# A change to a kernel

A Trainium2 kernel in raw Bass. Each change is traced through the code before it is run; then its result is given, and at the end why.

## The inputs

From the reference program:

~~~python
kernel_name = 'mk_macaron_d2_jaxref_r8_7416b0'
~~~

The reference program's inputs, by name, type and shape:

~~~text
L0_attn_x: float32 [4, 1024, 128]
L0_attn_Wq: float32 [128, 128]
L0_attn_bq: float32 [128]
L0_attn_Wk: float32 [128, 128]
L0_attn_bk: float32 [128]
L0_attn_Wv: float32 [128, 128]
L0_attn_bv: float32 [128]
L0_attn_Wo: float32 [128, 128]
L0_attn_bo: float32 [128]
L0_attn_projection: float32 [16, 32, 8]
L0_ffn_expert_sel: float32 [32, 128]
L0_ffn_keys: float32 [32, 128, 64]
L0_ffn_values: float32 [32, 64, 128]
L1_attn_P_q: float32 [16, 128, 64]
L1_attn_P_k: float32 [16, 128, 64]
L1_attn_P_v: float32 [16, 128, 64]
L1_attn_P_o: float32 [16, 128, 64]
L1_ffn_Wg: float32 [128, 8]
L1_ffn_W1: float32 [8, 128, 512]
L1_ffn_b1: float32 [8, 512]
L1_ffn_W2: float32 [8, 512, 128]
L1_ffn_b2: float32 [8, 128]
~~~

## The kernel

This version passes the check below. Parts that the changes do not touch are left out, as marked.

~~~python
from contextlib import ExitStack
from dataclasses import dataclass
from typing import Callable
import concourse.bass as bass
from concourse import mybir
F32 = mybir.dt.float32
F32R = mybir.dt.float32r
BF16 = mybir.dt.bfloat16
I32 = mybir.dt.int32
U32 = mybir.dt.uint32
ALU = mybir.AluOpType
ACT = mybir.ActivationFunctionType
AX = mybir.AxisListType
P = 128
BATCH, SEQ = 4, 1024
T = BATCH * SEQ
NT = T // P
BT = 4
BLK = BT * P
NB = T // BLK
LN_EPS = 1e-5
E0, F0, TOP0 = 32, 64, 4
# ... lines 23 to 28 left out
E1, F1 = 8, 512
# ... lines 30 to 41 left out
ROWS = E1 * REGION + BLK
# ... lines 43 to 53 left out
def build(nc, I, out):
# ... lines 55 to 66 left out
    xh = sb("xh", [P, T], F32R)
    xl = sb("xl", [P, T], F32R)
# ... lines 69 to 85 left out
    later = sb("later", [P, T], F32, later_mem)
    later_mem.close()
    spare_sets_room = sb("spare_sets_room", [P, T], F32R)
    gate = sb("gate", [P, NT, 32], F32)
    ident = sb("ident", [P, P], F32)
    before = sb("before", [P, P], BF16)
# ... lines 92 to 95 left out
    sel32 = sb("sel32", [P, E0], F32)
# ... lines 97 to 116 left out
    psum = top.enter_context(nc.psum_tensor("psum", [P, 8, BLK], F32))
    def bank(k):
        return psum[:, k, :]
    def tiles(k):
        return psum[:, k, :].rearrange("p (t d) -> p t d", t=BT)
    def blk(i, n=BLK):
        return bass.ds(i * n, n)
# ... lines 124 to 131 left out
    spare_v, spare_p = sb("spare_v", [P, 1], F32), sb("spare_p", [P, 1], F32)
    def apart(e, spare):
        return e.tensor_tensor(spare[:], spare[:], spare[:], ALU.mult)
    LN_STEPS = 15
    def ln_step(e, i, k, step, xn_ready, nt=BT):
# ... lines 137 to 187 left out
    def split_dve(dve, S):
        def low(i):
            dve.wait_ge(S["xh_done"], i + 1)
            dve.tensor_tensor(xl[:, blk(i)], bank(i % 2), xh[:, blk(i)].bitcast(F32), ALU.subtract
                              ).then_inc(S["xl_done"], 1)
# ... lines 193 to 203 left out
    def split_pe(pe, S, beside=None):
# ... lines 205 to 254 left out
    f_dnh, f_dnl, f_dn = wreg[:, 2, :], wreg[:, 3, :], w32[:, 2, :]
# ... lines 256 to 261 left out
    def setup():
# ... lines 263 to 270 left out
        S = {n: sem("op_" + n) for n in names}
# ... lines 272 to 275 left out
        gtok, left = choice_rooms()
# ... lines 277 to 280 left out
        with nc.Block() as block:
# ... lines 282 to 306 left out
            def _(pool):
# ... lines 308 to 352 left out
                def low(i):
                    pool.wait_ge(S["xT_out"], i + 1)
                    pool.wait_ge(S["xh_done"], i + 1)
                    pool.tensor_tensor(xl[:, blk(i)], xT[:, blk(i)], xh[:, blk(i)].bitcast(F32), ALU.subtract)
                def rest_of(k, part, parts):
                    hi, lo, w = weights[k]
                    pool.wait_ge(cast, k + 1)
                    step = w.shape[1] // parts
# ... lines 361 to 373 left out
            def _(pe):
# ... lines 375 to 380 left out
                def logits_of(i):
                    pe.wait_ge(S["xT_out"], i + 1)
                    wait_past(pe, S["gate_in"], i - 1)
                    for t in range(BT):
                        last = pe.matmul(bank(B_L[i % 2])[:, t * E0:(t + 1) * E0], xT[:, blk(i * BT + t, P)], sel32[:],
                                         start=True, stop=True)
                    last.then_inc(S["logit_done"], 1)
                def small_ones():
# ... lines 389 to 399 left out
                    pe.matmul(bank(B_M)[:, BLK // 2:BLK // 2 + E1], mean_of[:], rawG[:], start=True, stop=True).then_inc(tr_done, 1)
# ... lines 401 to 413 left out
                pe.transpose(bank(B_P)[:, 0:E0], rawS[:], ident[0:E0, 0:E0]).then_inc(s_turned, 1)
# ... lines 415 to 426 left out
            def _(act):
                def normalise(i):
                    act.wait_ge(S["set"], i // HALF + 1)
                    wait_past(act, S["xT_done"], i - 1)
                    for t in range(BT):
                        at = i * BT + t
                        last = act.activation(ed[:, i % 2, t, :], x[:, at, :], ACT.Identity, bias=kept_nb[:, at:at + 1],
                                              scale=kept_rs[:, at:at + 1])
                    last.then_inc(S["xn_ready"], 1)
                def copy_xT(i):
                    act.wait_ge(S["xT_done"], i + 1)
                    act.activation(xT[:, blk(i)], bank(B_X[i % 2]), ACT.Copy).then_inc(S["xT_out"], 1)
                    act.activation(xh[:, blk(i)], bank(B_X[i % 2]), ACT.Copy).then_inc(S["xh_done"], 1)
                def squash(i):
                    act.wait_ge(S["logit_done"], i + 1)
                    wait_past(act, S["gate_set"], i - 1)
                    act.activation(gtok[i % 2][:, :, 0:E0], bank(B_L[i % 2])[:, 0:P].rearrange("p (t e) -> p t e", t=BT), ACT.Sigmoid
                                   ).then_inc(S["gate_in"], 1)
                def round_weights(k, load, count):
                    hi, lo, w = weights[k]
                    act.wait_ge(load, 16 * count)
                    act.activation(hi, w, ACT.Copy).then_inc(cast, 1)
                def little_ones():
                    act.wait_ge(wp_done, 2)
                    act.activation(pbd, bank(B_P), ACT.Copy).then_inc(wp_out, 1)
                    act.activation(turned_w, bank(B_W)[:, 0:2 * P], ACT.Copy).then_inc(wp_out, 1)
                    act.activation(b_cols, bcol[:, 1:2].to_broadcast([P, P]), ACT.Copy).then_inc(wp_out, 1)
                    act.wait_ge(tr_done, 1)
                    act.activation(b1c[:], bank(B_M)[:, 0:NF1], ACT.Copy)
                    act.activation(b2c[:], bank(B_M)[:, NF1:NF1 + E1], ACT.Copy).then_inc(a_hi, 1)
                def fold(k):
                    act.wait_ge(folded, k + 1)
                    if k < 2:
                        src = bank((B_V, B_W)[k])
                        act.activation(raw_fold[:, k, :], src, ACT.Copy).then_inc(fold_raw, 1)
                        act.activation((wkp, wqp)[k][:, 0], src, ACT.Copy).then_inc(fold_out, 1)
# ... lines 463 to 472 left out
                act.activation(sel32[:], bank(B_P)[:, 0:E0], ACT.Copy).then_inc(s_set, 1)
# ... lines 474 to 491 left out
            def _(dve):
                n = 0
                def then(ins):
                    nonlocal n
                    n += 1
                    ins.then_inc(S["step"], 1)
                    dve.wait_ge(S["step"], n)
# ... lines 499 to 504 left out
                def choose(k):
                    dve.wait_ge(S["gate_in"], k + 1)
                    choose_gates(dve, k, S, gtok[k % 2], left[k % 2])
                dve.memset(spare_v[:], 0.0).then_inc(zeroed, 1)
                dve.wait_ge(zeroed, 1)
                for a in range(2):
                    last = dve.memset(gtok[a][:, :, E0:], FILL)
                last.then_inc(S["filled"], 1)
                dve.wait_ge(S["filled"], 1)
# ... lines 514 to 521 left out
                for k in range(NB):
                    choose(k)
                    if k == 6:
                        dve.wait_ge(tr_done, 1)
                        dve.wait_ge(a_hi, 1)
                        dve.tensor_tensor(wg_centred[:], rawG[:], bank(B_M)[:, BLK // 2:BLK // 2 + E1], ALU.subtract)
    top8 = sb("top8", [P, BT, 8], F32)
    GW = E0 + 8 - TOP0
    FILL = -1.0
    def product3(pe, dst, wh, wl, i, start=True, stop=True):
        pe.matmul(dst, wh, xl[:, blk(i)], start=start, stop=False)
        pe.matmul(dst, wl, xh[:, blk(i)], start=False, stop=False)
        return pe.matmul(dst, wh, xh[:, blk(i)], start=False, stop=stop)
    def wait_past(e, semaphore, count):
        if not isinstance(count, int) or count > 0:
            e.wait_ge(semaphore, count)
    def choice_rooms():
# ... lines 539 to 558 stand in the diff
    run, place = sb("run", [P, (E1 + 1) * 2 * BT], F32), sb("place", [P, E1, 2 * BT], F32)
    taken, shift = sb("taken", [P, E1], F32), sb("shift", [P, E1], F32)
# ... lines 561 to 565 left out
    N = NT * E1
    L, G = (own[:, k, :].rearrange("p (t e) -> p t e", t=NT) for k in range(2))
    before_all, upto, pos = later[:, 0:1], later[:, 1:1 + 2 * N], later[:, 0:2 * N]
# ... lines 569 to 571 left out
    ends = later[:, 0:(2 * E1 + 1) * NT].rearrange("p (e t) -> p e t", t=NT)[:, :, 0]
    A = later[:, 4 * N:5 * N].rearrange("p (t e) -> p t e", t=NT)
    tmp = later[:, 6 * N:8 * N].rearrange("p (c e t) -> p c e t", c=2, e=E1)
    adj, both, sums, s1, s2 = (later[:, 8 * N + a:8 * N + a + w] for a, w in ((0, 2 * E1), (16, 2 * E1), (32, 2 * NT), (96, NT),
# ... lines 576 to 580 left out
    def choose_step(dve, i, k, S, found):
        four = blk(i, BT)
        if k < COUNT_AT:
            step = S["pick_step"]
            wait_past(dve, step, COUNT_AT * i + k)
        else:
            step = S["place_step"]
            wait_past(dve, step, PLACES * i + k - COUNT_AT)
        if k == 0:
            dve.wait_ge(S["logit_done"], i + 1)
# ... lines 591 to 638 left out
        last.then_inc(step, 1)
# ... lines 640 to 644 left out
    def fill_row(act, i, t, S):
# ... lines 646 to 648 left out
        at = i * BT + t
        last = act.activation(row_of(i)[:, t, :, 0:P], x[:, at:at + 1, :].to_broadcast([P, 2, P]), ACT.Identity,
                              bias=kept_nb[:, at:at + 1], scale=kept_rs[:, at:at + 1])
        last.then_inc(S["filled"], 1)
# ... lines 653 to 656 left out
    def send_rows(pool, i, S):
# ... lines 658 to 660 left out
        pool.wait_ge(S["filled"], BT * (i + 1))
        pool.wait_ge(S["tagged"], i + 1)
        apart(pool, spare_p).then_inc(S["spaced"], 1)
# ... lines 664 to 671 left out
    def experts(dve, S):
        n = 0
        def then(ins):
            nonlocal n
            n += 1
            ins.then_inc(S["end_step"], 1)
            dve.wait_ge(S["end_step"], n)
# ... lines 679 to 696 left out
        dve.tensor_copy(expert_of[:], found[:, 0:SPARSE + 2]).then_inc(S["listed"], 1)
# ... lines 698 to 711 left out
        dve.tensor_tensor(pos, pos, bank(2), ALU.add).then_inc(S["sorted"], 1)
# ... lines 713 to 744 left out
    def heads_sems():
        return {n: sem("heads_" + n) for n in ("q_load", "k_load", "v_load", "o_load", "q_scaled", "q_hi", "k_hi", "v_hi",
                                               "o_dealt", "o_turned")}
# ... lines 748 to 766 left out
        act.activation(raw_q, raw_q, ACT.Copy, scale=-LOGIT_SCALE).then_inc(H["q_scaled"], 1)
# ... lines 768 to 786 left out
    MOE_AT = 10
    staged = w32[:, 3, :].rearrange("p (a w n) -> p a w n", a=2, w=2)
    def moe_sems():
        return {"load": [sem(f"moe_load{a}") for a in range(2)], "cast": sem("moe_cast"), "split": sem("moe_split")}
# ... lines 791 to 806 left out
    def gated(ph, nf, up, dn, func, scale):
        names = ["up_done", "g_done", "act_done", "hg_done", "hi_done", "lo_dve", "lo_pool", "dn_done", "oT_ready",
                 "back_done", "added", "xn_ready", "xT_done", "xh_done", "xl_done", "step", "blanked"]
        S = {n: sem(f"{ph}_{n}") for n in names}
        B_UP, B_G, B_OUT, B_BACK, B_XT = (0, 1), (2, 3), (4, 7), 5, 6
# ... lines 812 to 837 left out
        def tensor(pe):
            def up_product(i, j, at, odd):
# ... lines 840 to 842 left out
                product3(pe, bank(B_UP[j % 2]), col(up[0], j), col(up[1], j), i).then_inc(S["up_done"], 1)
# ... lines 844 to 866 left out
            def next_xT(i, first):
                pe.wait_ge(S["xn_ready"], i + 1)
                if not first:
                    pe.wait_ge(S["xl_done"], i)
                for t in range(BT):
                    last = pe.transpose(tiles(B_XT)[:, t, :], xn[:, t, :], ident[:])
                last.then_inc(S["xT_done"], 1)
# ... lines 874 to 886 left out
        def scalar(act):
# ... lines 888 to 893 left out
            def high(i, j, first):
# ... lines 895 to 898 left out
                act.activation(hh[:, j % SLOTS, :], hg[:, j % 2, :], ACT.Copy).then_inc(S["hi_done"], 1)
            def evacuate(i, odd, first):
# ... lines 901 to 903 left out
                act.activation(oT, bank(B_OUT[odd]), ACT.Copy, scale=scale).then_inc(S["oT_ready"], 1)
            def next_high(i):
                act.wait_ge(S["xT_done"], i + 1)
                act.activation(xh[:, blk(i)], bank(B_XT), ACT.Copy).then_inc(S["xh_done"], 1)
# ... lines 908 to 920 left out
        def vector(dve):
# ... lines 922 to 929 left out
            def low(i, j, at):
                n = i * nf + j
                dve.wait_ge(S["hi_done"], n + 1)
                if at >= 1 or j >= SLOTS:
                    dve.wait_ge(S["dn_done"], n - SLOTS + 1)
                dve.tensor_tensor(hl[:, j % SLOTS, :], hg[:, j % 2, :], hh[:, j % SLOTS, :].bitcast(F32),
                                  ALU.subtract).then_inc(S["lo_dve"], 1)
# ... lines 937 to 940 left out
            def normalise(i, k, first):
                if k == 0:
                    dve.wait_ge(S["added"], i + 1)
                if k == LN_STEPS - 1 and not first:
                    dve.wait_ge(S["xT_done"], i)
                ln_step(dve, i, k, S["step"], S["xn_ready"])
            def next_low(i):
                dve.wait_ge(S["xh_done"], i + 1)
                dve.tensor_tensor(xl[:, blk(i)], bank(B_XT), xh[:, blk(i)].bitcast(F32),
                                  ALU.subtract).then_inc(S["xl_done"], 1)
            def one_block(i, at, odd, live=True):
                for j in range(nf):
                    if live:
                        apply_gate(i, j, at, odd)
                        if j >= 1 and by_dve(j - 1):
                            low(i, j - 1, at)
                    for k, first in tail_blocks(i, at, j, AT_ADD):
                        add_residual(k, first)
                    for n in range(LN_STEPS):
                        for k, first in tail_blocks(i, at, j, AT_LN + n // RATE):
                            normalise(k, n, first)
                    for k, first in tail_blocks(i, at, j, AT_LOW):
                        next_low(k)
            all_blocks(dve, one_block)
        def gpsimd(pool):
            def low(i, j, first):
                n = i * nf + j
                pool.wait_ge(S["hi_done"], n + 1)
                if not first or j >= SLOTS:
                    pool.wait_ge(S["dn_done"], n - SLOTS + 1)
                pool.tensor_tensor(hl[:, j % SLOTS, :], hg[:, j % 2, :], hh[:, j % SLOTS, :].bitcast(F32),
                                   ALU.subtract).then_inc(S["lo_pool"], 1)
            def one_block(i, at, odd, live=True):
                for j in range(nf):
                    if live and not by_dve(j):
                        low(i, j, at == 0)
            all_blocks(pool, one_block)
# ... lines 978 to 991 stand in the diff
        EVAC, BACK, ADD, TURN, COPY, LOGIT, ROOT = 2, 2, 3, 4, 4, 5, 4
        NORM = [4] * 3 + [5] * 5
        LATE = nf < NF0
        if LATE:
            PICK, COUNT, PLACE, LAST_COUNT, LAST_PLACE = [7] * 6 + [8] * 5, 13, 14, 9, 10
            FILL, TAG = 7, 8
        else:
            PICK, COUNT, PLACE, LAST_COUNT, LAST_PLACE = [6] * 6 + [7] * 5, 8, 9, 8, 9
            FILL, TAG = 5, 5
# ... lines 1001 to 1009 left out
            return [divmod(n, nf)] if 0 <= n < NB * nf else []
# ... lines 1011 to 1018 stand in the diff
                wait_past(pe, S["hid_done"], n - len(B_UP) + 1)
                product3(pe, bank(B_UP[n % len(B_UP)]), col(up[0], j), col(up[1], j), i).then_inc(S["up_done"], 1)
            def down_product(i, j):
# ... lines 1022 to 1025 left out
                pe.matmul(bank(B_OUT[i % 2]), col(dn, j), hidden[:, n % HID, :], start=(j == 0), stop=(j == nf - 1)
                          ).then_inc(S["dn_done"], 1)
# ... lines 1028 to 1033 stand in the diff
            def turn_x(k):
                pe.wait_ge(S["added"], k + 1)
                for t in range(BT):
                    last = pe.transpose(tiles(B_TURN)[:, t, :], x[:, k * BT + t, :], ident[:])
                last.then_inc(S["xT_done"], 1)
            def logits_of(k):
                pe.wait_ge(S["xT_copied"], k + 1)
                if k >= 1 and not LATE:
                    pe.wait_ge(S["place_step"], PLACES * (k - 1) + 3)
                for t in range(BT):
                    at = RAW_AT + t * E1
                    last = pe.matmul(bank(B_R)[:, at:at + E1], xT[:, t * P:(t + 1) * P], wg_centred[:], start=True, stop=True)
                last.then_inc(S["logit_done"], 1)
            def count(k):
                pe.wait_ge(S["pick_step"], COUNT_AT * (k + 1))
                chosen = m16[:, :, blk(k, BT)].rearrange("p (c e) t -> p e c t", c=2)
                w = 2 * E1 * BT
# ... lines 1051 to 1064 stand in the diff
                    for k in blocks_at(i, j, LOGIT):
                        logits_of(k)
                    for k in blocks_at(i, j, TURN):
# ... lines 1068 to 1074 stand in the diff
            count_all(pe, S)
        def scalar(act):
            def copy_gates(i):
                act.wait_ge(S["g_done"], i + 1)
                wait_past(act, S["hid_done"], (i - 1) * nf)
                act.activation(hg[:, i % 2, :], bank(B_G), ACT.Copy).then_inc(S["g_copied"], 1)
            def evacuate(k):
                act.wait_ge(S["dn_done"], nf * (k + 1))
                wait_past(act, S["back_done"], k)
                act.activation(oT, bank(B_OUT[k % 2]), ACT.Copy, scale=scale).then_inc(S["oT_ready"], 1)
            def copy_xT(k):
# ... lines 1086 to 1096 stand in the diff
                        deviation(act, k, S)
                    for k in blocks_at(i, j, EVAC):
                        evacuate(k)
# ... lines 1100 to 1109 stand in the diff
            act.wait_ge(S["logits_scaled"], 1)
            act.activation(G, L, ACT.Exp).then_inc(S["exp_done"], 1)
        def vector(dve):
            def apply_gates(i, j):
# ... lines 1114 to 1119 left out
                if relu:
# ... lines 1121 to 1124 left out
            def add_residual(k):
                dve.wait_ge(S["back_done"], k + 1)
                xb = x[:, blk(k, BT), :]
                dve.tensor_tensor(xb, xb, tiles(B_TURN), ALU.add).then_inc(S["added"], 1)
# ... lines 1129 to 1134 stand in the diff
                        apply_gates(i, j)
                    for k in last_apart(i, j, PLACE, LAST_PLACE):
                        if LATE and k + 1 < NB:
# ... lines 1138 to 1143 stand in the diff
                    for k in blocks_at(i, j, TAG):
                        tag_rows(dve, k, S)
                    for k in blocks_at(i, j, ADD):
                        add_residual(k)
                    for n in range(NORMS):
                        for k in blocks_at(i, j, NORM[n]):
                            measure_step(dve, k, n, S)
# ... lines 1151 to 1166 stand in the diff
        return Stage(S, tensor, scalar, vector, gpsimd, sync)
    UNROLL = SEQ // BLK
    KVN = P + 1 + HPC
    NORMS = 8
    def measure_step(dve, k, n, S):
        v, y0, z = var[:], rs[:], rt[:]
        y = kept_rs[:, blk(k, BT)]
        if n == 0:
            dve.wait_ge(S["added"], k + 1)
        wait_past(dve, S["step"], NORMS * k + n)
        if n == 3:
            dve.wait_ge(S["root"], k + 1)
        if n == 0:
            apart(dve, spare_v)
            for t in range(BT):
                last = dve.bn_stats(st[:, t, :], x[:, k * BT + t, :])
        elif n == 1:
            apart(dve, spare_v)
# ... lines 1185 to 1200 left out
        last.then_inc(S["step"], 1)
    def deviation(act, k, S):
        act.wait_ge(S["step"], NORMS * k + 2)
# ... lines 1204 to 1210 left out
    def linear_kv():
        names = ("kv_done", "f_done", "biased", "squared", "reduced", "rooted", "n_set", "inv", "spread", "scaled", "f_ready", "cleared",
                 "sums_done", "fin_step", "y_ready", "turned", "kept", "summed", "ks_read", "w_load")
        S = {n: sem(f"a0_{n}") for n in names}
        B_F, B_KV, B_X, B_T = (0, 1, 2), (3, 4), (5, 6), 7
        KVT, FEATS = w0[:, :, 1:3, :].rearrange("p a k n -> p a (k n)"), wkp
        def there(i):
            return 0 <= i < NB
# ... lines 1219 to 1222 left out
        STEPS = NB + UNROLL + 2
# ... lines 1224 to 1227 left out
        with nc.Block() as block:
# ... lines 1229 to 1287 left out
            def _(sp):
# ... lines 1289 to 1292 left out
                sp.wait_ge(S["w_load"], 16 * (P // E0))
            @block.gpsimd
            def _(pool):
                for a in range(2):
                    last = pool.memset(feat_k[a][:, :, :, P:P + 1], 1.0)
                last.then_inc(S["cleared"], 1)
# ... lines 1299 to 1306 left out
            def _(act):
                for i in range(NB):
# ... lines 1309 to 1316 left out
                    act.activation(k_inv[i % 2].rearrange("p t c (h d) -> p (t c h) d", d=HD0),
                                   rn[:].unsqueeze(2).to_broadcast([P, BT * H0, HD0]), ACT.Copy).then_inc(S["spread"], 1)
            @block.vector
            def _(dve):
# ... lines 1321 to 1374 left out
                dve.wait_ge(S["cleared"], 1)
                for i in range(STEPS):
# ... lines 1377 to 1387 left out
                        finish(b)
                    for b in batch_at(i, KEEP):
# ... lines 1390 to 1408 stand in the diff
            @block.tensor
            def _(pe):
# ... lines 1411 to 1421 left out
                def attend(i, k):
# ... lines 1423 to 1425 left out
                    else:
                        wait_past(pe, S["den_step"], 2 * i - 1)
# ... lines 1428 to 1443 left out
                def project(i):
                    pe.wait_ge(S["o_ready"], i + 1)
                    wait_past(pe, S["added"], i)
                    for t in range(BT):
                        last = pe.matmul(tiles(B_Y)[:, t, :], o_cols[:, t * P:(t + 1) * P], wo0[:], start=True, stop=True)
# ... lines 1449 to 1465 stand in the diff
                        features(i, 0)
                    if there(i - 2):
                        turn_wide(i - 2)
                    if there(i):
                        features(i, 1)
                        norms(i)
# ... lines 1472 to 1479 stand in the diff
                    if there(i):
# ... lines 1481 to 1486 left out
            def _(act):
# ... lines 1488 to 1501 left out
                def widen(i):
                    act.wait_ge(S["inv"], i + 1)
                    wait_past(act, S["w_turned"], i)
                    act.activation(r_wide.rearrange("p (g d) -> p g d", d=HD0), rn[:].unsqueeze(2).to_broadcast([P, BT * H0, HD0]),
                                   ACT.Copy).then_inc(S["wide"], 1)
                def normalise(i):
                    act.wait_ge(S["scaled"], i + 1)
                    wait_past(act, S["xT_done"], i)
                    for t in range(BT):
# ... lines 1511 to 1530 stand in the diff
                    if there(i):
                        square(i)
# ... lines 1533 to 1567 stand in the diff
                    dve.wait_ge(S["n_set"], i + 1)
                    dve.wait_ge(S["num_done"], i + 1)
# ... lines 1570 to 1572 left out
                def denominator(i):
                    dve.wait_ge(S["den_done"], i + 1)
                    wait_past(dve, S["d_turned"], i)
                    dve.scalar_tensor_tensor(q_den[:], q_norm[:, i % 2, :], kv_flat[:, i // UNROLL, 1:2], bank(B_DEN), ALU.mult, ALU.add
                                             ).then_inc(S["den_step"], 1)
                    dve.wait_ge(S["den_step"], 2 * i + 1)
                    dve.scalar_tensor_tensor(q_den[:], q_norm[:, i % 2, :], DEN_MIN, q_den[:], ALU.mult, ALU.max).then_inc(S["den_set"], 1)
                    apart(dve, spare_v).then_inc(S["den_step"], 1)
# ... lines 1581 to 1588 left out
                    dve.tensor_tensor(o_cols, q_num[:], bank(B_T), ALU.mult).then_inc(S["o_ready"], 1)
                def add_residual(i):
# ... lines 1591 to 1603 stand in the diff
                    if there(i - 3):
                        add_residual(i - 3)
                        for k in range(2):
                            measure_step(dve, i - 3, k, S)
                    if there(i - 2):
# ... lines 1609 to 1623 stand in the diff
                 "b1_set", "b2_set", "oT_ready", "back_done", "y_out", "spaced", "weight_step", "weighted")
        S = {n: sem(f"{ph}_{n}") for n in names}
        x_load, to_load, y_sent = ([sem(f"{ph}_{n}{a}") for a in range(2)] for n in ("x_load", "to_load", "y_sent"))
        w_now = xh[:].rearrange("p (a k n) -> p a k n", a=2, k=4)
        xb = xl[:, 0:4 * BLK].rearrange("p (a k n) -> p a k n", a=2, k=2)
        x_in = row[:].rearrange("p s c w -> p (s c w)")[:, 0:2 * BLK].rearrange("p (a t d) -> p a t d", a=2, t=BT)
        y_row = ed
        gates = gate[:].rearrange("p t e -> p (t e)")
        hid = [r[:, 0, :], r[:, 1, :], gates[:, 0:BLK], gates[:, BLK:]]
        yT = hg[:, 0, :]
        B_UP, B_OUT, B_BACK, B_XT = (0, 1, 2, 3), (4, 7), 5, 6
# ... lines 1635 to 1639 left out
            def there(self):
                return self.loop or 0 <= self.c < SPARSE
# ... lines 1642 to 1653 left out
        def sync(sp):
            def rows_from(sp, b):
                first = sp.value_load(row_at[0:1, bass.ds(b.n + 1, 1)], min_val=0, max_val=ROWS - BLK)
# ... lines 1657 to 1668 left out
            sp.wait_ge(before["listed"], 1)
# ... lines 1670 to 1672 left out
        def tensor(pe):
            def turn(b):
                pe.wait_ge(x_load[b.odd], 16 * (b.half + 1))
                if b.past(1):
                    pe.wait_ge(S["xl_done"], b.n)
# ... lines 1678 to 1680 left out
            def up(b, j):
# ... lines 1682 to 1684 left out
                if j == 0:
                    pe.wait_ge(S["xl_done"], b.n + 1)
                    pe.wait_ge(S["w_up"], b.n + 1)
                dst, cols = bank(B_UP[j]), slice(j * P, (j + 1) * P)
                high, low = (w_now[:, b.odd, k, cols] for k in (0, 1))
# ... lines 1690 to 1692 left out
            def down(b, j):
# ... lines 1694 to 1699 left out
                high, low = (w_now[:, b.odd, k, cols] for k in (2, 3))
# ... lines 1701 to 1720 left out
            pe.wait_ge(before["sorted"], 1)
            iterations(pe, one)
        def scalar(act):
# ... lines 1724 to 1732 left out
            def high(b, j):
# ... lines 1734 to 1737 left out
                act.activation(hh[:, j, :], hid[j], ACT.Copy).then_inc(S["hi_done"], 1)
# ... lines 1739 to 1745 left out
            def next_high(b):
                act.wait_ge(S["xt_done"], b.n + 1)
                if b.past(2):
                    act.wait_ge(S["up_done"], (b.n - 1) * Q)
                act.activation(xb[:, b.odd, 0], bank(B_XT), ACT.Copy).then_inc(S["xh_done"], 1)
# ... lines 1751 to 1764 left out
        def vector(dve):
            def low(b, j):
                n = b.n * Q + j
                dve.wait_ge(S["hi_done"], n + 1)
                if b.past(1):
                    dve.wait_ge(S["dn_done"], n - Q + 1)
                dve.tensor_tensor(hl[:, j, :], hid[j], hh[:, j, :].bitcast(F32), ALU.subtract
                                  ).then_inc(S["lo_done"], 1)
# ... lines 1773 to 1792 left out
            def next_low(b):
                dve.wait_ge(S["xh_done"], b.n + 1)
                dve.tensor_tensor(xb[:, b.odd, 1], bank(B_XT), xb[:, b.odd, 0].bitcast(F32), ALU.subtract
                                  ).then_inc(S["xl_done"], 1)
# ... lines 1797 to 1846 left out
        S = {n: sem(f"{ph}_{n}") for n in names}
# ... lines 1848 to 1925 left out
    def softmax_diagonal():
        names = ("projected", "out_act", "out_dve", "k_hi", "k_lo", "q_hi", "q_lo", "multiplied", "scored", "mx_done", "diag_in",
                 "exp_done", "own_turned", "arg_set", "all_exp", "inverted", "p_set", "blanked")
        S = {n: sem(f"a1_{n}") for n in names}
# ... lines 1930 to 1990 left out
        with nc.Block() as block:
# ... lines 1992 to 2014 left out
            def _(pe):
# ... lines 2016 to 2084 left out
                pe.wait_ge(S["exp_done"], UNITS * NS)
                turn_own(PER - 1, bank(0)).then_inc(S["own_turned"], 1)
            @block.scalar
            def _(act):
                def copy_out(v):
                    for k, (kind, half) in enumerate(PROJECT):
                        if half == 0:
                            wait_copy(act, v, k, kind)
                            act.activation(copy_of(v, kind, half), bank(project_bank(v, k)), ACT.Copy).then_inc(S["out_act"], 1)
# ... lines 2094 to 2097 left out
                for u in range(UNITS):
                    if u < UNITS - 1:
                        copy_out(u + 1)
                    for n, q in enumerate(ORDER):
                        for a in range(2):
# ... lines 2103 to 2108 left out
                            last.then_inc(S["exp_done"], 1)
# ... lines 2110 to 2112 left out
            def _(dve):
# ... lines 2114 to 2131 left out
                def arguments(b, src):
                    all_t = arg[:, b * QT:(b + 1) * QT, :].rearrange("p (c k) e -> p c k e", k=2)
                    dve.wait_ge(S["exp_done"], (b + 1) * PAIRS * NS)
                    dve.tensor_tensor(all_t, all_t, turned_own(src), ALU.subtract).then_inc(S["arg_set"], 1)
# ... lines 2136 to 2152 left out
                dve.wait_ge(S["exp_done"], UNITS * NS)
# ... lines 2154 to 2163 left out
    ffn = dict(nf=NF0, up=(f_uph, f_upl), scale=0.5)
# ... lines 2165 to 2173 left out
    def gated_and_moe(ph, moe, final, **kind):
        sort = sorted_ffn(ph, **kind)
        experts_of = moe_experts(moe + "e", sort.S)
        combine = moe_combine(moe + "c", experts_of.S, final)
        with nc.Block() as block:
            @block.sync
            def _(sp):
                sort.sync(sp)
                experts_of.sync(sp)
                combine.sync(sp)
            @block.tensor
            def _(pe):
                sort.tensor(pe)
                experts_of.tensor(pe)
                combine.tensor(pe)
            @block.scalar
            def _(act):
                sort.scalar(act)
                experts_of.scalar(act)
                combine.scalar(act)
            @block.vector
            def _(dve):
                sort.vector(dve)
                experts_of.vector(dve)
                combine.vector(dve)
            @block.gpsimd
            def _(pool):
                sort.gpsimd(pool)
                experts_of.gpsimd(pool)
                combine.gpsimd(pool)
    setup()
    end_phase()
    gated_alone("f0", dn=(f_dnh, f_dnl), func=ACT.Relu, **ffn)
    end_phase()
    linear_kv()
# ... lines 2209 to 2215 stand in the diff
    gated_and_moe("a1o", "m1", True, dn=o_dn, relu=False, **heads)
    top.close()
# ... lines 2218 to 2237 left out
~~~

## The check

Each version is built for the chip and then run in the instruction-level simulator with its race detector on. The run must end, and the outputs must be finite and agree with the reference within bounds. A version can fail by a data race, a semaphore race, a deadlock, NaN or inf, wrong values, a read of memory that it has not written, or a refusal by the build. The simulator fills memory that was never written with NaN and refuses most reads of bytes that still belong to an earlier tile. The race detector takes semaphore waits and drains, with what follows from them, as order. Queue order serves between TensorE's matmuls and transposes, except in the row-tile case below; on another engine it does not order a compute instruction's write after an earlier compute instruction's read, whatever the distance. It also counts as data races, when nothing orders them, two engines on one PSUM bank and 32-partition quadrant, reads included; two matmuls from different row tiles of one tiling mode into one bank and quadrant; and two Pool instructions in which different Q7 cores both read or both write the same 16 partitions, the cores being counted from each operand's start partition. A wait on an engine's compute instruction covers its earlier compute instructions. Most reads of SBUF or PSUM bytes last written under another tensor's name are refused, padding included.

## Change 1, to the kernel above

~~~diff
--- before.py
+++ after.py
@@ -539,20 +539,23 @@
         gtok = [r[:, a, 0:BT * GW].rearrange("p (t e) -> p t e", t=BT) for a in range(2)]
         left = [hg[:, a, 0:BT * GW].rearrange("p (t e) -> p t e", t=BT) for a in range(2)]
         return gtok, left
-    def choose_gates(dve, k, S, gtok, left):
-        apart(dve, spare_v)
-        for t in range(BT):
-            last = dve.max(top8[:, t, :], gtok[:, t, 0:E0])
-        last.then_inc(S["max_done"], 1)
-        dve.wait_ge(S["max_done"], k + 1)
-        dve.memset(top8[:, :, TOP0:], FILL).then_inc(S["top_set"], 1)
-        dve.wait_ge(S["top_set"], k + 1)
-        apart(dve, spare_v)
-        for t in range(BT):
-            last = dve.match_replace(left[:, t, :], top8[:, t, :], gtok[:, t, :], 0.0)
-        last.then_inc(S["rest_set"], 1)
-        dve.wait_ge(S["rest_set"], k + 1)
-        dve.tensor_tensor(gate[:, blk(k, BT), :], gtok[:, :, 0:E0], left[:, :, 0:E0], ALU.subtract).then_inc(S["gate_set"], 1)
+    def choose_gates(dve, k, S, gtok, left, parts=(0, 1, 2)):
+        if 0 in parts:
+            apart(dve, spare_v)
+            for t in range(BT):
+                last = dve.max(top8[:, t, :], gtok[:, t, 0:E0])
+            last.then_inc(S["max_done"], 1)
+        if 1 in parts:
+            dve.wait_ge(S["max_done"], k + 1)
+            dve.memset(top8[:, :, TOP0:], FILL).then_inc(S["top_set"], 1)
+            dve.wait_ge(S["top_set"], k + 1)
+            apart(dve, spare_v)
+            for t in range(BT):
+                last = dve.match_replace(left[:, t, :], top8[:, t, :], gtok[:, t, :], 0.0)
+            last.then_inc(S["rest_set"], 1)
+        if 2 in parts:
+            dve.wait_ge(S["rest_set"], k + 1)
+            dve.tensor_tensor(gate[:, blk(k, BT), :], gtok[:, :, 0:E0], left[:, :, 0:E0], ALU.subtract).then_inc(S["gate_set"], 1)
     m16 = sb("m16", [P, 2 * E1, NT], BF16)
     eq, rest = (sb(n, [P, BT, E1], F32) for n in ("eq", "rest"))
     most, top_at = sb("most", [P, BT], F32), sb("top_at", [P, BT], F32)
@@ -978,14 +981,17 @@
         def sync(sp):
             blank_rows(sp, S["blanked"])
         return Stage(S, tensor, scalar, vector, gpsimd, sync)
-    def sorted_ffn(ph, nf, up, dn, relu, scale, load_heads=False):
+    def sorted_ffn(ph, nf, up, dn, relu, scale, first=False):
         names = ("up_done", "g_done", "g_copied", "hid_done", "dn_done", "oT_ready", "back_done", "added", "step", "root", "scaled",
                  "xT_done", "xT_copied", "logit_done", "r_init", "pick_step", "place_step", "counted", "filled", "tagged", "spaced", "all_counted",
-                 "end_step", "logits_scaled", "pos_step", "listed", "sorted", "exp_done")
+                 "end_step", "logits_scaled", "pos_step", "listed", "sorted", "exp_done", "routed", "gate_in", "cleared", "max_done",
+                 "top_set", "rest_set", "gate_set")
         S = {n: sem(f"{ph}_{n}") for n in names}
         S["sent"] = [sem(f"{ph}_sent{a}") for a in range(2)]
-        H = heads_sems() if load_heads else None
-        M = moe_sems() if load_heads else None
+        H, M = (heads_sems(), moe_sems()) if first else (None, None)
+        ROUTE, SQUASH, CHOICE = 9, 10, (11, 12, 13)
+        GATES_AT = nf - 2 if first else nf - 3
+        gtok, left = (r[:, a, 0:BT * GW].rearrange("p (t e) -> p t e", t=BT) for a in range(2))
         B_UP, B_G, B_OUT, B_TURN, B_R = (0, 1, 2), 3, (4, 7), 5, 6
         BEHIND = 2
         xT = ed[:, 0].rearrange("p t d -> p (t d)")
@@ -1011,8 +1017,15 @@
         def col(w, j):
             return w[:, j * P:(j + 1) * P]
         def tensor(pe):
+            def route(i):
+                wait_past(pe, S["xT_copied"], i - 1)
+                for t in range(BT):
+                    last = pe.matmul(bank(B_TURN)[:, t * E0:(t + 1) * E0], later[:, blk(i * BT + t, P)], sel32[:], start=True, stop=True)
+                last.then_inc(S["routed"], 1)
             def gates_of(i):
                 wait_past(pe, S["g_copied"], i)
+                if first:
+                    pe.wait_ge(S["gate_set"], i + 1)
                 spread_gates(pe, bank(B_G), i).then_inc(S["g_done"], 1)
             def up_product(i, j):
                 n = i * nf + j
@@ -1028,6 +1041,8 @@
             def back(k):
                 pe.wait_ge(S["oT_ready"], k + 1)
                 wait_past(pe, S["xT_copied"], k)
+                if first:
+                    pe.wait_ge(S["gate_in"], min(k + 2, NB))
                 for t in range(BT):
                     last = pe.transpose(tiles(B_TURN)[:, t, :], oT[:, t * P:(t + 1) * P], ident[:])
                 last.then_inc(S["back_done"], 1)
@@ -1051,14 +1066,19 @@
                 for a, m in enumerate((before, onesb)):
                     last = pe.matmul(bank(B_R)[:, a * w:(a + 1) * w], m[:], chosen, start=True, stop=True)
                 last.then_inc(S["counted"], 1)
-            gates_of(0)
+            if first:
+                route(0)
             for i in range(PERIODS):
                 for j in range(nf):
                     if i < NB:
                         up_product(i, j)
+                    if i == 0 and j == 2:
+                        gates_of(0)
                     for k, m in behind(i, j):
                         down_product(k, m)
-                    if j == nf - 3 and i < NB - 1:
+                    if first and j == ROUTE and i < NB - 1:
+                        route(i + 1)
+                    if j == GATES_AT and i < NB - 1:
                         gates_of(i + 1)
                     for k in last_apart(i, j, COUNT, LAST_COUNT):
                         count(k)
@@ -1068,7 +1088,7 @@
                         turn_x(k)
                     for k in blocks_at(i, j, BACK):
                         back(k)
-            if load_heads:
+            if first:
                 heads_pe(pe, H)
             pe.wait_ge(S["hid_done"], NB * nf)
             pe.wait_ge(S["g_copied"], NB)
@@ -1086,11 +1106,20 @@
                 act.wait_ge(S["xT_done"], k + 1)
                 wait_past(act, S["logit_done"], k)
                 act.activation(xT, bank(B_TURN), ACT.Copy).then_inc(S["xT_copied"], 1)
+            def squash(i):
+                act.wait_ge(S["routed"], i + 1)
+                wait_past(act, S["gate_set"], i)
+                act.activation(gtok[:, :, 0:E0], bank(B_TURN)[:, 0:P].rearrange("p (t e) -> p t e", t=BT), ACT.Sigmoid
+                               ).then_inc(S["gate_in"], 1)
+            if first:
+                squash(0)
             copy_gates(0)
             for i in range(PERIODS):
                 for j in range(nf):
-                    if load_heads and j == MOE_AT and i < E1:
+                    if first and j == MOE_AT and i < E1:
                         moe_high(act, M, i)
+                    if first and j == SQUASH and i < NB - 1:
+                        squash(i + 1)
                     for k in blocks_at(i, j, COPY):
                         copy_xT(k)
                     for k in blocks_at(i, j, ROOT):
@@ -1100,10 +1129,11 @@
                     for t in range(BT):
                         for k in blocks_at(i, j, FILL + t):
                             fill_row(act, k, t, S)
-                    if j == nf - 2 and i < NB - 1:
+                    if j == GATES_AT + 1 and i < NB - 1:
                         copy_gates(i + 1)
-            if load_heads:
+            if first:
                 act.wait_ge(M["split"], E1)
+                act.wait_ge(S["gate_set"], NB)
                 heads_high(act, H)
                 heads_deal(act, H)
                 heads_turned(act, H)
@@ -1129,6 +1159,15 @@
             dve.tensor_scalar(taken[:], iota[:, 0:E1], float(REGION), None, ALU.mult).then_inc(S["r_init"], 1)
             dve.memset(run[:, 0:1], 0.0).then_inc(S["r_init"], 1)
             dve.wait_ge(S["r_init"], 2)
+            def choose(i, parts=(0, 1, 2)):
+                if 0 in parts:
+                    dve.wait_ge(S["gate_in"], i + 1)
+                    wait_past(dve, S["step"], NORMS * (i - 1))
+                choose_gates(dve, i, S, gtok, left, parts)
+            if first:
+                dve.memset(gtok[:, :, E0:], FILL).then_inc(S["cleared"], 1)
+                dve.wait_ge(S["cleared"], 1)
+                choose(0)
             for i in range(PERIODS):
                 for j in range(nf):
                     if i < NB:
@@ -1138,6 +1177,9 @@
                             dve.wait_ge(S["logit_done"], k + 2)
                         for n in range(COUNT_AT, CHOOSE):
                             choose_step(dve, k, n, S, bank(B_R))
+                    for part, at in enumerate(CHOICE):
+                        if first and j == at and i < NB - 1:
+                            choose(i + 1, (part,))
                     for n in range(COUNT_AT):
                         for k in blocks_at(i, j, PICK[n]):
                             choose_step(dve, k, n, S, bank(B_R))
@@ -1151,16 +1193,16 @@
             experts(dve, S)
             dve.wait_ge(S["step"], NORMS * NB)
             dve.tensor_tensor(L, L, kept_rs[:].unsqueeze(2).to_broadcast([P, NT, E1]), ALU.mult).then_inc(S["logits_scaled"], 1)
-            if load_heads:
+            if first:
                 heads_low(dve, H)
             positions(dve, S)
         def gpsimd(pool):
             for k in range(NB):
-                if load_heads:
+                if first:
                     moe_low(pool, M, k)
                 send_rows(pool, k, S)
         def sync(sp):
-            if load_heads:
+            if first:
                 moe_load(sp, M)
                 sp.wait_ge(S["dn_done"], NB * nf)
                 heads_load(sp, H, S)
@@ -1390,19 +1432,15 @@
                         keep(b)
                     for b in batch_at(i, SPREAD):
                         spread(b)
-    q_xT = later[:, 0:2 * BLK].rearrange("p (a n) -> p a n", a=2)
-    q_gtok = later[:, 2 * BLK:2 * BLK + 4 * BT * GW].rearrange("p (k t e) -> p k t e", k=4, t=BT)
-    q_left = [later[:, 4 * BLK + a * BT * GW:4 * BLK + (a + 1) * BT * GW].rearrange("p (t e) -> p t e", t=BT) for a in range(2)]
     feat_q = [raw_flat[:, a * NCH * BLK:(a + 1) * NCH * BLK].rearrange("p (c n) -> p c n", c=NCH) for a in range(2)]
     q_sq, r_wide, o_cols, q_raw = r[:, 0, :], r[:, 1, :], hg[:, 0, :], hg[:, 1, :]
     def linear_q():
         names = ("q_done", "squared", "nn_done", "rooted", "n_set", "s_done", "relu_done", "num_done", "den_done", "num_set", "den_step",
                  "den_set", "d_turned", "inv", "wide", "w_turned", "o_ready", "y_done", "added", "step", "root", "scaled", "xn_ready",
-                 "xT_done", "xT_out", "xh_done", "low_done", "logit_done", "logit_out", "gate_in", "filled", "max_done", "top_set", "rest_set",
-                 "gate_set")
+                 "xT_done", "xT_out")
         S = {n: sem(f"a0q_{n}") for n in names}
         B_Q, B_S, B_NUM, B_DEN, B_T, B_XT, B_Y = 0, (1, 2), 3, 4, 5, 6, 7
-        STEPS = NB + 5
+        STEPS = NB + 4
         def there(i):
             return 0 <= i < NB
         with nc.Block() as block:
@@ -1449,17 +1487,10 @@
                     last.then_inc(S["y_done"], 1)
                 def next_xT(i):
                     pe.wait_ge(S["xn_ready"], BT * (i + 1))
-                    wait_past(pe, S["logit_out"], i)
+                    wait_past(pe, S["xT_out"], i)
                     for t in range(BT):
                         last = pe.transpose(tiles(B_XT)[:, t, :], xn[:, t, :], ident[:])
                     last.then_inc(S["xT_done"], 1)
-                def logits_of(i):
-                    pe.wait_ge(S["xT_out"], i + 1)
-                    pe.wait_ge(S["xh_done"], i + 1)
-                    for t in range(BT):
-                        last = pe.matmul(bank(B_XT)[:, t * E0:(t + 1) * E0], q_xT[:, i % 2, t * P:(t + 1) * P], sel32[:],
-                                         start=True, stop=True)
-                    last.then_inc(S["logit_done"], 1)
                 for i in range(STEPS):
                     if there(i):
                         query(i)
@@ -1472,8 +1503,6 @@
                         features(i, 2)
                     if there(i - 2):
                         project(i - 2)
-                    if there(i - 4):
-                        logits_of(i - 4)
                     if there(i - 1):
                         attend(i - 1, 0)
                         attend(i - 1, 1)
@@ -1511,20 +1540,10 @@
                         at = i * BT + t
                         act.activation(xn[:, t, :], x[:, at, :], ACT.Identity, bias=kept_nb[:, at:at + 1],
                                        scale=kept_rs[:, at:at + 1]).then_inc(S["xn_ready"], 1)
-                def copy_xT(i):
+                def next_high(i):
                     act.wait_ge(S["xT_done"], i + 1)
-                    wait_past(act, S["low_done"], i - 1)
-                    act.activation(q_xT[:, i % 2], bank(B_XT), ACT.Copy).then_inc(S["xT_out"], 1)
-                    act.activation(xh[:, blk(i)], bank(B_XT), ACT.Copy).then_inc(S["xh_done"], 1)
-                def logits_out(i):
-                    act.wait_ge(S["logit_done"], i + 1)
-                    wait_past(act, S["gate_set"], i - 3)
-                    act.activation(q_gtok[:, i % 4, :, 0:E0], bank(B_XT)[:, 0:P].rearrange("p (t e) -> p t e", t=BT), ACT.Copy
-                                   ).then_inc(S["logit_out"], 1)
-                def squash(i):
-                    both = q_gtok[:, i % 4 - 1:i % 4 + 1].rearrange("p k t e -> p (k t) e")[:, :, 0:E0]
-                    act.wait_ge(S["logit_out"], i + 1)
-                    act.activation(both, both, ACT.Sigmoid).then_inc(S["gate_in"], 2)
+                    act.activation(xh[:, blk(i)], bank(B_XT), ACT.Copy)
+                    act.activation(later[:, blk(i)], bank(B_XT), ACT.Copy).then_inc(S["xT_out"], 1)
                 for i in range(STEPS):
                     if there(i - 2):
                         widen(i - 2)
@@ -1533,35 +1552,21 @@
                         features(i, 0)
                         features(i, 1)
                     if there(i - 4):
-                        copy_xT(i - 4)
+                        next_high(i - 4)
                     if there(i):
                         root(i)
                         features(i, 2)
-                    if there(i - 4):
-                        logits_out(i - 4)
                     if there(i - 3):
                         deviation(act, i - 3, S)
                         normalise(i - 3)
                     if there(i):
                         features(i, 3)
-                    if there(i - 4) and i % 2:
-                        squash(i - 4)
             @block.gpsimd
             def _(pool):
-                def norm(i):
+                for i in range(NB):
                     pool.wait_ge(S["rooted"], i + 1)
                     wait_past(pool, S["den_set"], i - 1)
                     pool.tensor_scalar(q_norm[:, i % 2, :], q_raw, NORM_EPS, None, ALU.add).then_inc(S["n_set"], 1)
-                def low(i):
-                    pool.wait_ge(S["xT_out"], i + 1)
-                    pool.wait_ge(S["xh_done"], i + 1)
-                    pool.tensor_tensor(xl[:, blk(i)], q_xT[:, i % 2], xh[:, blk(i)].bitcast(F32), ALU.subtract
-                                       ).then_inc(S["low_done"], 1)
-                for i in range(STEPS):
-                    if there(i):
-                        norm(i)
-                    if there(i - 4):
-                        low(i - 4)
             @block.vector
             def _(dve):
                 def numerator(i):
@@ -1591,13 +1596,9 @@
                     dve.wait_ge(S["y_done"], i + 1)
                     xb = x[:, blk(i, BT), :]
                     dve.tensor_tensor(xb, xb, tiles(B_Y), ALU.add).then_inc(S["added"], 1)
-                def choose(k):
-                    dve.wait_ge(S["gate_in"], k // 2 * 2 + 2)
-                    dve.wait_ge(S["den_step"], 2 * min(k + 6, NB))
-                    dve.wait_ge(S["step"], NORMS * min(k + 4, NB))
-                    choose_gates(dve, k, S, q_gtok[:, k % 4], q_left[k % 2])
-                last = dve.memset(q_gtok[:, :, :, E0:].rearrange("p k t e -> p (k t) e"), FILL).then_inc(S["filled"], 1)
-                dve.wait_ge(S["filled"], 1)
+                def next_low(i):
+                    dve.wait_ge(S["xT_out"], i + 1)
+                    dve.tensor_tensor(xl[:, blk(i)], later[:, blk(i)], xh[:, blk(i)].bitcast(F32), ALU.subtract)
                 for i in range(STEPS):
                     if there(i - 2):
                         inverse(i - 2)
@@ -1609,15 +1610,14 @@
                         quotient(i - 2)
                     if there(i - 3):
                         measure_step(dve, i - 3, 2, S)
+                    if there(i - 4):
+                        next_low(i - 4)
                     if there(i - 3):
                         for k in range(3, NORMS):
                             measure_step(dve, i - 3, k, S)
                     if there(i - 1):
                         numerator(i - 1)
                         denominator(i - 1)
-                    if there(i - 6):
-                        choose(i - 6)
-                choose(NB - 1)
     def moe_experts(ph, before):
         Q = F1 // P
         names = ("up_done", "act_done", "hi_done", "lo_done", "dn_done", "xt_done", "xh_done", "xl_done", "w_up", "w_dn",
@@ -2209,7 +2209,7 @@
     end_phase()
     linear_q()
     end_phase()
-    gated_and_moe("f1", "m0", False, dn=f_dn, relu=True, load_heads=True, **ffn)
+    gated_and_moe("f1", "m0", False, dn=f_dn, relu=True, first=True, **ffn)
     end_phase()
     softmax_diagonal()
     end_phase()
~~~

### Trace

1. Hunks in order.
   - `choose_gates` gains `parts`; it touches top8, gtok, left, gate.
   - `sorted_ffn` swaps `load_heads` for `first`, adds seven semaphores (routed, gate_in, cleared, max_done, top_set, rest_set, gate_set), ROUTE/SQUASH/CHOICE, GATES_AT, and gtok/left in `r[:, 0]` and `r[:, 1]`.
   - `tensor`: `route` writes bank B_TURN (5) from `later` and sel32. `gates_of` waits for gate_set and `back` for gate_in. `gates_of(0)` moves to j == 2.
   - `scalar`: `squash` reads bank 5 into gtok; `copy_gates` moves to GATES_AT + 1; a gate_set wait stands before the heads work.
   - `vector`: `choose`, and a memset of gtok's pad.
   - gpsimd and sync: a rename.
   - `linear_q`: logits, squash and choose go. xT goes into all of `later`, low moves from Pool to DVE, STEPS becomes NB + 4.
   - The f1 call passes `first=True`.

2. Sizes: NB = 8, BT = 4, BLK = 512, GW = 32 + 8 - 4 = 36, so BT * GW = 144 columns of a 512-column half of r. E0 * F0 / 128 = 16, taken as nf for f1, so GATES_AT = 14 and `copy_gates` is at 15.

3. linear_q, act to DVE. `next_high(i)` waits xT_done i+1, writes xh without an increment, then `later[:, blk(i)]` with xT_out. A wait on the later instruction covers the earlier one, so `dve.wait_ge(S["xT_out"], i + 1)` in `next_low` covers both operands. Both inputs are SBUF and start at partition 0, so they share a quadrant. The only PSUM reads are act's, and `next_xT` waits xT_out i before it rewrites bank 6.

4. linear_q, progress. Step i on DVE: `quotient(i-2)`, measure step 2, `next_low(i-4)`. Act's `next_high(i-4)` precedes `root(i)`; it needs `next_xT(i-4)`, whose xn_ready comes from `normalise(i-4)` in step i-1. The call site of `next_xT` is left out. A PE wait in `project(i-2)` is met by `quotient(i-2)`, ahead of `next_low` on DVE. The last trip is i = 11 = NB + 3, which handles block 7; STEPS = 12 reaches it. Nothing waits for the removed gate semaphores.

5. Who writes `later` before `route`? Blocks 0 to 7 are all written by `next_high` under that name, and an end_phase follows. Matmul operands later[:, 128 columns] and sel32 are both F32, as the old `q_xT` and sel32 were. Inside f1, the views upto, pos, A, tmp and sums are `later` as well; where these are named in the printed lines, they belong to the tail, after `experts(dve, S)`. DVE by then has waited gate_in 8, after routed 8, so PE's last read is ordered. `spare_sets_room` is allocated after `later_mem.close()` and may overlie `later`; its uses are left out, so a mid-phase write under that name cannot be checked.

6. Bank 5, period 0. `route(0)` then `squash(0)` read it. `route(1)` at j = 9 has `wait_past(..., 0)`, which is no wait. Is squash(0)'s read ordered before it? PE passed `gates_of(0)` at j = 2, which waits gate_set 1; DVE set that after gate_in 1. Ordered.

7. Bank 5, middle period i = 3. `back(2)` at j = 2 waits `gate_in` 4, that is squash(3), issued in period 2 at j = 10. `add_residual(2)` reads and increments added; `turn_x(2)` waits added 3; `copy_xT(2)` gives xT_copied 3. `route(4)` at j = 9 waits `xT_copied` 3. `squash(4)` at j = 10 reads. Then `back(3)` in period 4 waits gate_in 5. Every handover of the bank has a wait, so no two engines meet there.

8. Bank 5, end. `route(7)` runs in period 6; `back(6)` waits min(8, 8) = 8 in period 7 and `back(7)` waits 8. No ninth gate_in is asked for.

9. Deadlock in period i? PE at j = 14 waits gate_set i+2. DVE gives it at j = 13 after `apply_gates(i, 13)`, which needs up_done through 13, already issued by PE. The up_product at j = 14 needs hid_done for j = 11. `squash(i+1)` on act needs `route(i+1)` from PE j = 9; PE's count waits pick steps DVE does by j = 7. `copy_gates(i+1)` at j = 15 follows `gates_of`. For block 0: up products 0, 1 and 2 fill three banks without waiting, then `gates_of(0)`, and only then `down_product(0, 0)`. act runs `squash(0)` before `copy_gates(0)`. The cycle closes nowhere. moe_high's waits at act j = 10 are left out.

10. Same-engine hazards on DVE. max writes top8 after the earlier match_replace read it: rest_set was waited in part 2. match_replace rewrites left after the earlier subtraction read it: `choose(i+1)` waits gate_in i+2, and `squash(i+1)` waited gate_set i+1, so the order is transitive. spare_v: part 0 waits `step` NORMS * i, which covers measure_step's aparts in that period; part 1 waits max_done, part 2 rest_set. Whether the last choose_step at j = 9 ends with an unwaited apart is in left-out lines.

11. r as gtok and left: printed f1 lines use hg, hidden, ed and row. The definition of `hidden` and the relu arm of apply_gates are left out, so a clash with r cannot be seen. The heads work gets `act.wait_ge(S["gate_set"], NB)` first.

12. The pad. `dve.memset(gtok[:, :, E0:], FILL)` sits inside sorted_ffn, where `FILL, TAG = 5, 5` is local, so the pad holds 5.0, not -1.0. choose_gates lies outside and still writes top8[4:] with -1.0. Does that spoil the gates? max reads only `gtok[:, t, 0:E0]`, so 5.0 is never a top value. match_replace looks for the top four, which lie in 0:E0 and are sigmoid values in 0 to 1, and for four -1.0 that now match nothing. An unmatched value should replace nothing; the subtraction reads columns 0:E0 only, giving the four gates as before. The Trainium skill does not say what a missing match does, so some risk stays. The pad is written, so it brings no NaN.

13. Second call, `first` False: H and M are None, GATES_AT = nf - 3 and copy at nf - 2 as before; only gates_of(0) moves behind three up products, with three banks to hold them.

14. Forecast: the riskiest new accesses are bank 5 shared by route and back, closed by `pe.wait_ge(S["gate_in"], min(k + 2, NB))` and route's xT_copied wait, and the pad of 5.0, closed by max and the subtraction reading only 0:E0. No printed line fails. Remaining doubt is the unmatched -1.0 (wrong gates) and hidden uses of r, spare_v and `later`. A pass is the likelier result.

Verdict before the run: it passes the check (chance of passing: 66 in 100).

### Result

The version passed the check. It also gave the right result on a Trainium2 chip.

## Why change 1 passed

A near version failed with a data race:

~~~text
PsumBankConflict: PSUM bank conflict (core 0): DVE READ(psum) and the earlier Activation READ(psum) both use PSUM bank 6, partitions 0-31, and nothing orders them: the earlier instruction is Activation instruction #412 and engine DVE is only synchronized with Activation instructions through #411.
Prior Instruction I-5505 : ACT Activation out=[dt.float32@later_set:[[4096, 128], [1, 512]]] in=[dt.float32@psum_set+3072:[[4096, 128], [1, 512]], 0, 1, 0] func=ActivationFunctionType.Copy  update:S[a0q_xT_out]++1
[cut]
~~~

From that version to this one:

~~~diff
--- before.py
+++ after.py
@@ -1438,5 +1438,5 @@
         names = ("q_done", "squared", "nn_done", "rooted", "n_set", "s_done", "relu_done", "num_done", "den_done", "num_set", "den_step",
                  "den_set", "d_turned", "inv", "wide", "w_turned", "o_ready", "y_done", "added", "step", "root", "scaled", "xn_ready",
-                 "xT_done", "xT_out", "xh_done", "xl_done")
+                 "xT_done", "xT_out")
         S = {n: sem(f"a0q_{n}") for n in names}
         B_Q, B_S, B_NUM, B_DEN, B_T, B_XT, B_Y = 0, (1, 2), 3, 4, 5, 6, 7
@@ -1488,5 +1488,4 @@
                 def next_xT(i):
                     pe.wait_ge(S["xn_ready"], BT * (i + 1))
-                    wait_past(pe, S["xl_done"], i)
                     wait_past(pe, S["xT_out"], i)
                     for t in range(BT):
@@ -1544,5 +1543,5 @@
                 def next_high(i):
                     act.wait_ge(S["xT_done"], i + 1)
-                    act.activation(xh[:, blk(i)], bank(B_XT), ACT.Copy).then_inc(S["xh_done"], 1)
+                    act.activation(xh[:, blk(i)], bank(B_XT), ACT.Copy)
                     act.activation(later[:, blk(i)], bank(B_XT), ACT.Copy).then_inc(S["xT_out"], 1)
                 for i in range(STEPS):
@@ -1599,6 +1598,6 @@
                     dve.tensor_tensor(xb, xb, tiles(B_Y), ALU.add).then_inc(S["added"], 1)
                 def next_low(i):
-                    dve.wait_ge(S["xh_done"], i + 1)
-                    dve.tensor_tensor(xl[:, blk(i)], bank(B_XT), xh[:, blk(i)].bitcast(F32), ALU.subtract).then_inc(S["xl_done"], 1)
+                    dve.wait_ge(S["xT_out"], i + 1)
+                    dve.tensor_tensor(xl[:, blk(i)], later[:, blk(i)], xh[:, blk(i)].bitcast(F32), ALU.subtract)
                 for i in range(STEPS):
                     if there(i - 2):
~~~

The most delicate place is `next_high(i)` in `linear_q`. ScalarE reads PSUM bank 6 (`B_XT`) twice: first into `xh`, then into `later`. VectorE then needs the low part.

In the near version `next_low` read the bank itself, `bank(B_XT)`, behind `dve.wait_ge(S["xh_done"], i + 1)`. That semaphore is incremented by the first activation only. The second activation, which carries `xT_out`, was still unordered with the VectorE read. The message says so: prior instruction I-5505 is the copy to `later_set` with `update:S[a0q_xT_out]++1`, Activation instruction #412, and DVE is synchronized only through #411. Two engines reading one bank and quadrant count as a conflict; the check states this, and the Trainium skill's PSUM page includes reads against reads.

This version waits `dve.wait_ge(S["xT_out"], i + 1)`, on the last activation, and takes its operand from `later[:, blk(i)]`, so VectorE no longer touches bank 6. By the check, a wait on an engine's compute instruction covers its earlier compute instructions, so `xh` is covered too. `wait_past(pe, S["xT_out"], i)` keeps the next transpose after both reads. In f1, bank 5 is kept apart by `route`'s `xT_copied` wait, `back`'s `gate_in` wait and, in the first period, `gate_set`.

The trace in hindsight. The forecast was right. Step 3 decided it: it names the `xT_out` wait, its cover of `xh`, and the absence of a VectorE read of bank 6. Steps 6 to 8 close bank 5.

Step 11's list misses a printed use of `r` in the same block: `moe_experts` has `hid = [r[:, 0, :], r[:, 1, :], gates[:, 0:BLK], gates[:, BLK:]]`. Step 6 is loose in saying that `route(0)` reads bank 5: its matmuls write the bank, and `squash(0)` reads it.

Steps 4, 5, 9, 10 and 11 rested partly on left-out lines, and step 2 took nf as 16. The pass settles the doubts about `r`, `spare_v` and `later` for the checker. The right result on the chip, with the pad at 5.0, also settles step 12's doubt about unmatched values for the inputs run.

To carry over. When one engine reads a PSUM bank twice and a second engine follows, check that the second waits on the later read or takes its operand from the SBUF copy, because two reads of one bank and quadrant also conflict.
